# Staged query/key halves placed by DMA, with re-aliased setup and input buffers and a new order of the max passes

A Trainium2 kernel in raw Bass, reviewed for correctness before it was run.

## The reference

~~~python
import numpy as np
import jax
import jax.numpy as jnp
def _softmax(x, axis=-1):
    return jax.nn.softmax(x, axis=axis)
def _gelu(x):
    return jax.nn.gelu(x, approximate=True)
def _silu(x):
    return jax.nn.silu(x)
def _sigmoid(x):
    return jax.nn.sigmoid(x)
def _layernorm(x, axis=-1, eps=1e-5):
    m = jnp.mean(x, axis=axis, keepdims=True)
    v = jnp.var(x, axis=axis, keepdims=True)
    return (x - m) / jnp.sqrt(v + eps)
def _scatter_add(tgt, idx, src, axis=0):
    return tgt.at[idx].add(src)
def _segment_sum(src, seg, n):
    return jax.ops.segment_sum(src, seg, n)
kernel_name = 'mk_conv_seq_d1_conv_nhwc512_08b3f2'
def setup_inputs(seed: int = 0):
    np.random.seed(seed)
    _w = jnp.asarray
    def _rec_inputs():
        import jax
        import jax.numpy as jnp
        _gk = jax.random.key(seed)
        x = 7.22e-05 + 1 * jax.random.normal(jax.random.fold_in(_gk, 1), (16, 32, 32, 512), jnp.float32)
        return x
    x = _rec_inputs()
    def _L0_conv_setup():
        import jax, jax.numpy as jnp
        import numpy as np
        CH = 512
        HEADS = 8
        HEAD_CH = 64
        HIDDEN = HEADS * HEAD_CH
        GROUPS = 32
        EPS = 1e-05
        def group_norm(x, scale, offset):
            b, h, w, c = x.shape
            xg = x.reshape(b, h, w, GROUPS, c // GROUPS)
            mean = jnp.mean(xg, axis=(1, 2, 4), keepdims=True)
            var = jnp.var(xg, axis=(1, 2, 4), keepdims=True)
            xg = (xg - mean) * jax.lax.rsqrt(var + EPS)
            return xg.reshape(b, h, w, c) * scale + offset
        key = jax.random.key(seed)
        ks = jax.random.split(key, 6)
        x = jax.random.normal(ks[0], (16, 32, 32, CH), dtype=jnp.float32)
        gn_scale = jnp.ones((CH,), dtype=jnp.float32)
        gn_offset = jnp.zeros((CH,), dtype=jnp.float32)
        w_qkv = jax.random.normal(ks[1], (CH, 3 * HIDDEN), dtype=jnp.float32) * 0.02
        w_out = jax.random.normal(ks[2], (HIDDEN, CH), dtype=jnp.float32) * 0.02
        b_out = jax.random.normal(ks[3], (CH,), dtype=jnp.float32) * 0.02
        return {'x': x, 'gn_scale': gn_scale, 'gn_offset': gn_offset, 'w_qkv': w_qkv, 'w_out': w_out, 'b_out': b_out}
    _L0_conv_all = _L0_conv_setup()
    _L0_conv_in = {k: v for k, v in _L0_conv_all.items() if k in ('gn_scale', 'gn_offset', 'w_qkv', 'w_out', 'b_out', )}
    del _L0_conv_all
    return {
        "x": x,
        "L0_conv_gn_scale": _L0_conv_in["gn_scale"],
        "L0_conv_gn_offset": _L0_conv_in["gn_offset"],
        "L0_conv_w_qkv": _L0_conv_in["w_qkv"],
        "L0_conv_w_out": _L0_conv_in["w_out"],
        "L0_conv_b_out": _L0_conv_in["b_out"],
    }
def reference(x, L0_conv_gn_scale, L0_conv_gn_offset, L0_conv_w_qkv, L0_conv_w_out, L0_conv_b_out):
    import jax
    import jax.numpy as jnp
    def _L0_conv_ref(x, gn_scale, gn_offset, w_qkv, w_out, b_out):
        import jax, jax.numpy as jnp
        import numpy as np
        CH = 512
        HEADS = 8
        HEAD_CH = 64
        HIDDEN = HEADS * HEAD_CH
        GROUPS = 32
        EPS = 1e-05
        def group_norm(x, scale, offset):
            b, h, w, c = x.shape
            xg = x.reshape(b, h, w, GROUPS, c // GROUPS)
            mean = jnp.mean(xg, axis=(1, 2, 4), keepdims=True)
            var = jnp.var(xg, axis=(1, 2, 4), keepdims=True)
            xg = (xg - mean) * jax.lax.rsqrt(var + EPS)
            return xg.reshape(b, h, w, c) * scale + offset
        b, h, w, c = x.shape
        n = h * w
        xn = jax.nn.silu(group_norm(x, gn_scale, gn_offset))
        qkv = jnp.einsum('bxyc,cd->bxyd', xn, w_qkv)
        q, k, v = jnp.split(qkv, 3, axis=-1)
        def to_heads(a):
            a = a.reshape(b, n, HEADS, HEAD_CH)
            return jnp.transpose(a, (0, 2, 3, 1))
        q, k, v = (to_heads(q), to_heads(k), to_heads(v))
        q = q * HEAD_CH ** (-0.5)
        sim = jnp.einsum('bhdi,bhdj->bhij', q, k)
        attn = jax.nn.softmax(sim, axis=-1)
        out = jnp.einsum('bhij,bhdj->bhid', attn, v)
        out = jnp.transpose(out, (0, 2, 1, 3)).reshape(b, (h_ := h), w, HIDDEN) if False else jnp.transpose(out, (0, 2, 1, 3)).reshape(b, h, w, HIDDEN)
        out = jnp.einsum('bxyd,dc->bxyc', out, w_out) + b_out
        return out + x
    def _gn(v, G=32, eps=1e-5):
        B_, H_, W_, C_ = v.shape
        g = v.reshape(B_, H_, W_, G, C_ // G)
        m = jnp.mean(g, axis=(1, 2, 4), keepdims=True)
        s = jnp.var(g, axis=(1, 2, 4), keepdims=True)
        return ((g - m) / jnp.sqrt(s + eps)).reshape(v.shape)
    def _ln_c(v, eps=1e-6):
        m = jnp.mean(v, axis=-1, keepdims=True)
        s = jnp.var(v, axis=-1, keepdims=True)
        return (v - m) / jnp.sqrt(s + eps)
    def _ln_t(v, eps=1e-5):
        m = jnp.mean(v, axis=-1, keepdims=True)
        s = jnp.var(v, axis=-1, keepdims=True)
        return (v - m) / jnp.sqrt(s + eps)
    def _to_tokens(v):
        B_, H_, W_, C_ = v.shape
        return v.reshape(B_, H_ * W_, C_)
    def _from_tokens(t, like):
        return t.reshape(like.shape)
    x = _L0_conv_ref(x, L0_conv_gn_scale, L0_conv_gn_offset, L0_conv_w_qkv, L0_conv_w_out, L0_conv_b_out)
    return x
_drawn_inputs = setup_inputs
def setup_inputs(seed=0):
    import zlib
    import numpy as np
    out = dict(_drawn_inputs(seed))
    spreads = {'L0_conv_gn_scale': (1.0, 0.6), 'L0_conv_gn_offset': (0.0, 0.742)}
    factors = {'L0_conv_b_out': 3.014}
    for name, (base, spread) in spreads.items():
        noise = np.random.default_rng([zlib.crc32(name.encode()), seed]).standard_normal(out[name].shape)
        drawn = base * np.exp(spread * noise) if base else spread * noise
        out[name] = jnp.asarray(drawn.astype(out[name].dtype))
    for name, factor in factors.items():
        out[name] = (out[name] * factor).astype(out[name].dtype)
    return out
~~~

## The kernel before

This version passed the check below.

Parts that the change does not touch are left out, as marked.

~~~python
import numpy as np
import concourse.bass as bass
from concourse import mybir
from contextlib import ExitStack
F32, F16, I32 = mybir.dt.float32, mybir.dt.float16, mybir.dt.int32
ACT = mybir.ActivationFunctionType
ALU = mybir.AluOpType
AX = mybir.AxisListType
P = 128
B, TOK, CH = 16, 1024, 512
HEADS, HD = 8, 64
GROUP = 16
EPS = 1e-5
CC = CH // P
TB = TOK // P
HALF = 512
VW = 130
LO = HD + 1
PV_COLS = 3 * (LO + HD) + LO
UNITS = 64
TOP = 2.0 ** 14
ROWC = 2.0 ** 15
SHIFT_UP = 8 * float(np.log(2.0))
EXPONENT = 0x7F800000
RSQRT_GUESS = float(0x5F3759DF)
NEWTON = 3
NORMED_MAX = float(GROUP * TOK) ** 0.5
Q_SCALE, K_SCALE, V_SCALE = 3, 4, 5
DVE_STEPS = 7
MAX_PER_W = [3, 2, 3, 2, 3, 2, 1, 0]
def head_slot(pair, hh):
    return (pair % 2) * 2 + hh
def rows_of(hh):
    return slice(hh * HD, hh * HD + HD)
def v_slot(head):
    return head + 4 if head < 4 else head - 4
def top_uses(step, u, last=False):
# ... lines 38 to 45 left out
SIDE = [
    {0: "qk", 2: "qk", 4: "qk", 6: "qk", 1: "ot", 3: "ot", 5: "ot", 7: "ot",
     8: "out", 10: "out", 12: "out", 14: "out", 15: "out"},
    {0: "qk", 2: "qk", 4: "qk", 6: "qk", 1: "xt", 3: "xt", 5: "xt", 7: "xt", 8: "xt", 9: "xt", 10: "xt",
     11: "xt", 12: "out", 13: "out", 14: "out"},
    {0: "ot", 1: "ot", 2: "mean", 3: "qk", 4: "var", 5: "qk", 6: "qk", 7: "qk", 12: "v", 13: "v", 14: "v",
     15: "v"},
    {0: "qk", 2: "qk", 4: "qk", 6: "qk", 1: "ot", 3: "ot", 8: "v", 10: "v", 12: "v", 14: "v"},
]
OT_PAIRS = [(2, 3), (), (0,), (1,)]
SPLIT = ("qk", "v", "out")
def side_uses(step, u, first=False, last=False):
    kind = SIDE[step].get(u)
    if kind is None:
        return []
    n = sum(k == kind for at, k in SIDE[step].items() if at < u)
    if kind == "qk":
        return [] if last and step == 3 else [("qk", (step + 1) % 4, "qk"[n % 2], n // 2)]
    if kind == "ot":
# ... lines 65 to 72 left out
def side_before(step, u, first=False, last=False):
    if u > 0:
        return side_uses(step, u - 1, first, last)
    return side_uses(step - 1, 15, first, last) if step > 0 else []
def follows_split(step, u, first=False, last=False):
    return any(use[0] in SPLIT for use in side_before(step, u, first, last))
def image_of(use, b, step):
# ... lines 80 to 84 left out
def image_before(use, b, step, u):
    return image_of(use, b, step if u > 0 else step - 1)
PROLOGUE = ([("xt", t) for t in range(TB)] + [("mean", 0), ("var", 0)]
            + [("qk", 0, "qk"[i % 2], i // 2) for i in range(4)] + [("v", t) for t in range(TB)])
TOP_PROLOGUE = [("max", 0, 0, i // 2, i % 2) for i in range(16)] + [("shift", 0, 0, 0), ("shift", 0, 0, 1)]
EPILOGUE = [("ot", pair, half) for pair in (2, 3) for half in (0, 1)] + [("out", t) for t in range(TB)]
IMAGE_USES = [x for s in range(4) for u in range(16) for x in side_uses(s, u)]
HI_PARTS = {"qk": 2, "v": 1, "ot": 1}
class Count:
    PER_IMAGE = {"side": len(IMAGE_USES), "hi": sum(HI_PARTS.get(x[0], 0) for x in IMAGE_USES),
                 "top": HEADS * 18, "heads": HEADS}
    def __init__(self, side=0, hi=0, top=0, heads=0, mark=None):
        self.side, self.hi, self.top, self.heads, self.top_bank = side, hi, top, heads, 0
        self.mark = dict(mark or {"qk": 0, "v": 0, "ot": 0})
    def passed(self, use):
        if use[0] in ("max", "shift"):
            self.top = self.top + 1
            self.top_bank = 1 - self.top_bank
            if use[0] == "shift" and use[3] == 1:
                self.heads = self.heads + 1
            return
        self.side = self.side + 1
        self.hi = self.hi + HI_PARTS.get(use[0], 0)
        if use[0] in self.mark:
            self.mark[use[0]] = self.side
    def later(self, images):
        n = {name: images * per for name, per in self.PER_IMAGE.items()}
        then = Count(self.side + n["side"], self.hi + n["hi"], self.top + n["top"], self.heads + n["heads"],
                     {kind: at + n["side"] for kind, at in self.mark.items()})
        then.top_bank = self.top_bank
        return then
def wait(eng, sem, count):
    if not isinstance(count, int) or count > 0:
        eng.wait_ge(sem, count)
def conv_attention(nc, x, gamma, beta, w_qkv, w_out, b_out, out):
    x_blocks = x.rearrange("b h w c -> (b h w) c").rearrange("(n p) c -> n p c", p=P)
    out_blocks = out.rearrange("b h w c -> (b h w) c").rearrange("(n p) c -> n p c", p=P)
    ctx = ExitStack()
    with ctx:
        def sb(name, shape, dt):
            return ctx.enter_context(nc.sbuf_tensor(name, shape, dt))
        def ps(name, shape, dt):
            return ctx.enter_context(nc.psum_tensor(name, shape, dt))
        def sem(name):
            return ctx.enter_context(nc.semaphore(name))
# ... lines 130 to 142 left out
        tot = sb("tot", [P, 8], F32)
        cns = sb("cns", [P, 4], F32)
        absg = sb("absg", [P, CC], F32)
        absb = sb("absb", [P, CC], F32)
        bound = sb("bound", [P, CC], F32)
        bound16 = sb("bound16", [P, CC], F16)
        x_in = sb("x_in", [P, 2, CH], F32)
        work = sb("work", [P, 6 * TOK], F32)
        xT = work[:, 0:4 * TOK].rearrange("p (c n) -> p c n", c=CC)
        z = work[:, 4 * TOK:5 * TOK]
        th = work[:, 5 * TOK:6 * TOK]
        st = sb("st", [P, CC, 12], F32)
        mv = sb("mv", [P, CC, 2], F32)
        gn = sb("gn", [P, 16, CC], F32)
        gmean, dev, dev2, vd, veps, half_v, three_halves, half_bits, root, a_c, ma_c, b_c, ah, bh, az, bz = (
            gn[:, i, :] for i in range(16))
        nt = sb("nt", [P, 2, CC], F32)
        xn = sb("xn", [P, 2, CC, TOK], F16)
        K1 = sb("K1", [P, 4, TOK], F16)
        K2 = sb("K2", [P, 4, TOK], F16)
        Q1 = sb("Q1", [P, 4, TOK], F16)
        Q2 = sb("Q2", [P, 4, TOK], F16)
        V = sb("V", [P, TB, 12, VW], F16)
        mx = sb("mx", [P, 2, TB, 2], F32)
        mx8 = sb("mx8", [P, TB], F32)
        ms = sb("ms", [P, 2, TB], F16)
        P32 = sb("P32", [P, 2, 2 * HALF], F32)
        Ph = sb("Ph", [P, 4, 2 * HALF], F16)
        Pl = sb("Pl", [P, 4, 2 * HALF], F16)
        pv_sum = sb("pv_sum", [P, 2, 4, LO + HD], F32)
        den = sb("den", [P, 2, 4], F32)
        O32 = sb("O32", [P, 2, TB, P], F32)
        OT = sb("OT", [P, 2, CC, TOK], F16)
        res = sb("res", [P, 4, CH], F32)
        w_stage = work[:, :].rearrange("p (c n) -> p c n", c=CC)
        wo_stage = P32[:, :, :].rearrange("p a b -> p (a b)").rearrange("p (c n) -> p c n", c=CC)
        w_abs = xn[:, :, :, :].rearrange("p a c n -> p (a c n)")[:, 0:CC * 3 * CH].rearrange(
            "p (c n) -> p c n", c=CC)
        ST = ps("ST", [P, 2, 2 * HALF], F32)
        PV = ps("PV", [P, 512], F32)
        SD = ps("SD", [P, 512], F32)
        TP = ps("TP", [P, 2, 512], F32)
# ... lines 185 to 192 left out
        setup_done = sem("setup_done")
        x_loaded = [sem(f"x_loaded{i}") for i in range(2)]
        res_loaded = [sem(f"res_loaded{i}") for i in range(4)]
        res_biased = sem("res_biased")
        stored = [sem(f"stored{i}") for i in range(4)]
        side_filled = sem("side_filled")
        side_hi = sem("side_hi")
        side_drained = sem("side_drained")
        top_filled = sem("top_filled")
        top_drained = sem("top_drained")
        bn_done = sem("bn_done")
        chan_stats = sem("chan_stats")
        dve_step = sem("dve_step")
# ... lines 206 to 218 left out
        lo_dve = sem("lo_dve")
        lo_pool = sem("lo_pool")
        pv_done = sem("pv_done")
        pv_out = sem("pv_out")
        den_ready = sem("den_ready")
        o_normed = sem("o_normed")
        block = ctx.enter_context(nc.Block())
        @block.sync
        def _(sp):
            sp.dma_start(w_stage, w_qkv.rearrange("(c p) n -> p c n", p=P)).then_inc(w_loaded, 16)
            sp.dma_start(wo_stage, w_out.rearrange("(c p) n -> p c n", p=P)).then_inc(w_loaded, 16)
            sp.dma_start(gam[:], gamma.rearrange("(c p) -> p c", p=P), allow_slow_non_contiguous=True).then_inc(w_loaded, 16)
            sp.dma_start(bet[:], beta.rearrange("(c p) -> p c", p=P), allow_slow_non_contiguous=True).then_inc(w_loaded, 16)
            sp.dma_start(bias[:], b_out.rearrange("(o c) -> o c", o=1).to_broadcast([P, CH])
                         ).then_inc(w_loaded, 16)
            def load_x(image, t, filled):
                src = x_blocks[bass.ds(sp.snap(image * TB + t), 1)].rearrange("o p c -> p (o c)")
                wait(sp, side_filled, filled)
                sp.dma_start(x_in[:, t % 2, :], src).then_inc(x_loaded[t % 2], 16)
            def load_res(image, t):
                src = x_blocks[bass.ds(sp.snap(image * TB + t), 1)].rearrange("o p c -> p (o c)")
                wait(sp, stored[t % 4], 32 * image + 16 * (t // 4))
                sp.dma_start(res[:, t % 4, :], src).then_inc(res_loaded[t % 4], 16)
            def store(image, t, drained):
                dst = out_blocks[bass.ds(sp.snap(image * TB + t), 1)].rearrange("o p c -> p (o c)")
                wait(sp, side_drained, drained)
                sp.dma_start(dst, res[:, t % 4, :]).then_inc(stored[t % 4], 16)
            def step(b, s, cnt, first=False, last=False):
                filled = []
                if s == 2:
                    for t in range(4):
                        load_res(b, t)
                for u in range(16):
                    for use in side_uses(s, u, first, last):
# ... lines 253 to 257 left out
                        if use[0] == "out":
                            store(b - 1, use[1], cnt.side)
                            if use[1] < 4:
                                load_res(b - 1, use[1] + 4)
                    if s == 0 and u == 9 and not last:
                        load_x(b + 1, 0, cnt.side)
                        load_x(b + 1, 1, cnt.side)
            cnt = Count()
            for use in PROLOGUE:
                cnt.passed(use)
                if use[0] == "xt":
                    load_x(0, use[1], use[1] - 1)
            step(0, 0, cnt, first=True)
            step(0, 1, cnt, first=True)
            with sp.Fori(0, B - 2) as b:
                now = cnt.later(b)
                step(b, 2, now)
                step(b, 3, now)
                step(b + 1, 0, now)
# ... lines 277 to 288 left out
            for t in range(4):
                sp.wait_ge(stored[t], 32 * B)
        @block.gpsimd
        def _(pool):
# ... lines 293 to 326 left out
            def add_bias(image, t):
                pool.wait_ge(res_loaded[t % 4], 32 * image + 16 * (t // 4) + 16)
                nc.gpsimd.tensor_tensor(res[:, t % 4, :], res[:, t % 4, :], bias[:], ALU.add
                                        ).then_inc(res_biased, 1)
            def low_probs(b, v):
                pool.wait_ge(exp_done, UNITS * b + v + 1)
                wait(pool, pv_done, UNITS * b + v - 3)
                nc.gpsimd.tensor_tensor(Pl[:, v % 4, :], P32[:, v % 2, :], Ph[:, v % 4, :], ALU.subtract
                                        ).then_inc(lo_pool, 1)
# ... lines 336 to 342 left out
            LATE_BIAS = {(0, 12): 4, (0, 14): 5, (0, 15): 6, (1, 2): 7}
# ... lines 344 to 377 left out
        def _(act):
            act.wait_ge(setup_done, 1)
            def side(use, image, cnt):
                if use[0] in HI_PARTS:
                    act.wait_ge(side_filled, cnt.side + 1)
                if use[0] == "qk":
                    _, pair, which, half = use
                    dst, col = (Q1, Q_SCALE) if which == "q" else (K1, K_SCALE)
                    for hh in range(2):
                        r = rows_of(hh)
                        nc.scalar.activation(dst[r, head_slot(pair, hh), bass.ts(half, HALF)], SD[r, :],
                                             ACT.Identity, scale=sc[r, col:col + 1]).then_inc(side_hi, 1)
                if use[0] == "v":
                    wait(act, v_moved, image)
                    nc.scalar.activation(V[:, use[1], 4:12, 0:HD],
                                         SD[:].rearrange("p (h d) -> p h d", d=HD), ACT.Identity,
                                         scale=sc[:, V_SCALE:V_SCALE + 1]).then_inc(side_hi, 1)
                if use[0] == "ot":
                    _, pair, half = use
                    nc.scalar.activation(OT[:, 0, pair, bass.ts(half, HALF)], SD[:], ACT.Copy
                                         ).then_inc(side_hi, 1)
                cnt.passed(use)
            def silu_parts(image, c):
                act.wait_ge(coef_ready, image + 1)
                wait(act, xn_f32, 4 * image + c)
                nc.scalar.activation(z, xT[:, c, :], ACT.Identity, scale=az[:, c:c + 1], bias=bz[:, c:c + 1])
                nc.scalar.activation(th, xT[:, c, :], ACT.Tanh, scale=ah[:, c:c + 1], bias=bh[:, c:c + 1]
                                     ).then_inc(silu_ready, 1)
            def exponentials(b, v):
                act.wait_ge(scores_ready, UNITS * b + v + 1)
                if v % 2 == 0:
                    wait(act, lo_dve, 32 * b + v // 2)
                else:
                    wait(act, lo_pool, 32 * b + v // 2)
                nc.scalar.activation(P32[:, v % 2, :], ST[:, v % 2, :], ACT.Exp, scale=cns[:, 0:1])
                wait(act, pv_done, UNITS * b + v - 3)
                nc.scalar.activation(Ph[:, v % 4, :], ST[:, v % 2, :], ACT.Exp, scale=cns[:, 0:1]
                                     ).then_inc(exp_done, 1)
            def sums_out(b, half):
                act.wait_ge(pv_done, UNITS * b + 4 * half + 4)
                wait(act, o_normed, 16 * b + half - 1)
                nc.scalar.activation(pv_sum[:, half % 2].rearrange("p q c -> p (q c)")[:, 0:PV_COLS],
                                     PV[:, 0:PV_COLS], ACT.Copy).then_inc(pv_out, 1)
# ... lines 421 to 453 left out
        def _(dve):
            steps = [0]
            def then(ins):
                steps[0] += 1
                ins.then_inc(setup_step, 1)
                dve.wait_ge(setup_step, steps[0])
            def scale_of(dst, inverse, size):
                n = size.shape[1]
                then(nc.vector.tensor_scalar(size, size, 1e-30, None, ALU.max))
                then(nc.vector.tensor_scalar(pw[:, 0:n].bitcast(I32), size.bitcast(I32), EXPONENT, None,
                                             ALU.bitwise_and))
                then(nc.vector.tensor_scalar(inverse, pw[:, 0:n], 1.0 / TOP, None, ALU.mult))
                then(nc.vector.reciprocal(dst, inverse))
            nc.vector.memset(V[:], 1.0)
            nc.vector.memset(K2[:], ROWC)
            nc.vector.memset(three_halves, 1.5)
            dve.wait_ge(const_ready, 5)
            nc.vector.tensor_copy(ident16[:], ident32[:])
            dve.wait_ge(w_loaded, 16 * 5)
            then(nc.vector.tensor_reduce(red[:, 0:1], w_stage, AX.XY, ALU.max, apply_absolute_value=True))
            then(nc.vector.tensor_reduce(red[:, 1:2], wo_stage, AX.XY, ALU.max, apply_absolute_value=True))
            then(nc.vector.scalar_tensor_tensor(out=absg[:], in0=gam[:], scalar=-1.0, in1=gam[:],
# ... lines 476 to 478 left out
            then(nc.vector.scalar_tensor_tensor(out=bound[:], in0=absg[:], scalar=NORMED_MAX, in1=absb[:],
                                                op0=ALU.mult, op1=ALU.add))
            nc.vector.tensor_reduce(red[:, 2:3], bound[:], AX.X, ALU.max).then_inc(maxima_in, 1)
            dve.wait_ge(maxima_out, 1)
            scale_of(sc[:, 0:3], inv[:, 0:3], top[:, 0:3])
            then(nc.vector.tensor_scalar(wq[:, 0], w_stage, sc[:, 0:1], None, ALU.mult))
            then(nc.vector.scalar_tensor_tensor(out=wq[:, 1], in0=w_stage, scalar=sc[:, 0:1], in1=wq[:, 0],
                                                op0=ALU.mult, op1=ALU.subtract))
            then(nc.vector.tensor_scalar(wo[:, 0], wo_stage, sc[:, 1:2], None, ALU.mult))
            then(nc.vector.scalar_tensor_tensor(out=wo[:, 1], in0=wo_stage, scalar=sc[:, 1:2], in1=wo[:, 0],
                                                op0=ALU.mult, op1=ALU.subtract))
            then(nc.vector.scalar_tensor_tensor(out=w_abs, in0=wq[:, 0], scalar=-1.0, in1=wq[:, 0],
                                                op0=ALU.mult, op1=ALU.max))
            nc.vector.tensor_scalar(bound16[:], bound[:], sc[:, 2:3], None, ALU.mult).then_inc(bound_in, 1)
            dve.wait_ge(bound_out, 1)
            for i in range(3):
                then(nc.vector.tensor_reduce(top[:, 3 + i:4 + i], bound_psum[:, i, :], AX.X, ALU.max))
            scale_of(sc[:, 3:6], inv[:, 3:6], top[:, 3:6])
            then(nc.vector.tensor_scalar(tot[:, 0:3], inv[:, 3:6], inv[:, 0:1], inv[:, 2:3], ALU.mult, ALU.mult))
# ... lines 498 to 502 left out
            def side(use, image, cnt):
                kind = use[0]
                dve.wait_ge(side_filled, cnt.side + 1)
                if kind in HI_PARTS:
                    dve.wait_ge(side_hi, cnt.hi + 1)
                if kind == "qk":
                    _, pair, which, half = use
                    cols = bass.ts(half, HALF)
                    for hh in range(2):
                        r, other, slot = rows_of(hh), rows_of(1 - hh), head_slot(pair, hh)
                        hi, lo, col = ((Q1[r, slot, cols], Q2[r, slot, cols], Q_SCALE) if which == "q" else
                                       (K1[r, slot, cols], K1[other, slot, cols], K_SCALE))
                        if hh == 1:
                            dve.wait_ge(side_hi, cnt.hi + 2)
                        low = nc.vector.scalar_tensor_tensor(out=lo, in0=SD[r, :], scalar=sc[r, col:col + 1],
                                                             in1=hi, op0=ALU.mult, op1=ALU.subtract)
                    low.then_inc(side_drained, 1)
                    for hh in range(2):
                        r, other, slot = rows_of(hh), rows_of(1 - hh), head_slot(pair, hh)
                        if which == "q":
                            nc.vector.tensor_copy(Q1[other, slot, cols], Q1[r, slot, cols])
                        else:
                            nc.vector.tensor_copy(K2[r, slot, cols], K1[r, slot, cols])
                if kind == "v":
                    wait(dve, v_moved, image)
                    nc.vector.scalar_tensor_tensor(
                        out=V[:, use[1], 4:12, LO:LO + HD], in0=SD[:].rearrange("p (h d) -> p h d", d=HD),
                        scalar=sc[:, V_SCALE:V_SCALE + 1], in1=V[:, use[1], 4:12, 0:HD],
                        op0=ALU.mult, op1=ALU.subtract).then_inc(side_drained, 1)
                if kind == "ot":
                    _, pair, half = use
                    cols = bass.ts(half, HALF)
                    nc.vector.tensor_tensor(OT[:, 1, pair, cols], SD[:], OT[:, 0, pair, cols],
                                            ALU.subtract).then_inc(side_drained, 1)
                if kind == "out":
                    dve.wait_ge(res_biased, TB * image + use[1] + 1)
                    nc.vector.scalar_tensor_tensor(out=res[:, use[1] % 4, :], in0=SD[:],
                                                   scalar=cns[:, 1:2], in1=res[:, use[1] % 4, :],
                                                   op0=ALU.mult, op1=ALU.add).then_inc(side_drained, 1)
                if kind == "xt":
                    wait(dve, xn_lo, CC * image)
                    wait(dve, xn_hi, CC * image)
                    nc.vector.tensor_copy(xT[:, :, bass.ts(use[1], P)],
                                          SD[:].rearrange("p (c n) -> p c n", c=CC)
                                          ).then_inc(side_drained, 1)
                if kind == "mean":
                    n = DVE_STEPS * image
                    nc.vector.tensor_copy(gmean, SD[:, 0:CC]).then_inc(side_drained, 1)
                    dve.wait_ge(side_drained, cnt.side + 1)
                    nc.vector.tensor_tensor(dev, mv[:, :, 0], gmean, ALU.subtract).then_inc(dve_step, 1)
                    dve.wait_ge(dve_step, n + 1)
                    nc.vector.tensor_tensor(dev2, dev, dev, ALU.mult).then_inc(dve_step, 1)
                    dve.wait_ge(dve_step, n + 2)
                    nc.vector.tensor_tensor(vd, dev2, mv[:, :, 1], ALU.add).then_inc(dev_ready, 1)
                if kind == "var":
                    n = DVE_STEPS * image + 2
                    nc.vector.tensor_scalar(veps, SD[:, 0:CC], EPS, None, ALU.add
                                            ).then_inc(side_drained, 1)
                    dve.wait_ge(side_drained, cnt.side + 1)
                    nc.vector.tensor_scalar(half_v, veps, 0.5, None, ALU.mult)
                    nc.vector.tensor_scalar(half_bits.bitcast(I32), veps.bitcast(I32), 1, None,
# ... lines 564 to 567 left out
                cnt.passed(use)
            def shifts(hh, cnt):
                dve.wait_ge(top_drained, cnt.top)
                nc.vector.tensor_reduce(mx8[:], mx[:, hh], AX.X, ALU.max).then_inc(mx8_ready, 1)
                dve.wait_ge(mx8_ready, cnt.heads + 1)
                nc.vector.tensor_scalar(ms[:, hh, :], mx8[:], cns[:, 3:4], -1.0 / (HD * ROWC),
                                        ALU.subtract, ALU.mult).then_inc(shift_ready, 1)
            def top_use(use, cnt):
                dve.wait_ge(top_filled, cnt.top + 1)
                if use[0] == "max":
                    _, pair, hh, qb, kh = use
                    nc.vector.reduce_max(mx[:, hh, qb, kh:kh + 1], TP[:, cnt.top_bank], AX.X).then_inc(top_drained, 1)
                else:
                    _, pair, hh, half = use
# ... lines 582 to 587 left out
            def channel_stats(image, i, cnt):
                dve.wait_ge(side_drained, cnt.side)
                c, half = i // 2, i % 2
                stats = nc.vector.bn_stats(st[:, c, 6 * half:6 * half + 6], xT[:, c, bass.ts(half, HALF)])
# ... lines 592 to 598 left out
            def coefficients(image):
# ... lines 600 to 604 left out
                dve.wait_ge(dve_step, n + 2)
                nc.vector.tensor_tensor(b_c, bet[:], ma_c, ALU.subtract).then_inc(dve_step, 1)
                dve.wait_ge(dve_step, n + 3)
                nc.vector.tensor_scalar(ah, a_c, 0.5, None, ALU.mult)
                nc.vector.tensor_scalar(bh, b_c, 0.5, None, ALU.mult).then_inc(dve_step, 1)
                dve.wait_ge(dve_step, n + 4)
                nc.vector.tensor_scalar(az, ah, sc[:, 2:3], None, ALU.mult)
                nc.vector.tensor_scalar(bz, bh, sc[:, 2:3], None, ALU.mult).then_inc(coef_ready, 1)
            def silu(image, c):
                dve.wait_ge(silu_ready, CC * image + c + 1)
# ... lines 615 to 617 left out
                nc.vector.tensor_copy(xn[:, 0, c, :], xT[:, c, :]).then_inc(xn_hi, 1)
            def low_probs(b, v):
                dve.wait_ge(exp_done, UNITS * b + v + 1)
                wait(dve, pv_done, UNITS * b + v - 3)
                nc.vector.tensor_tensor(Pl[:, v % 4, :], P32[:, v % 2, :], Ph[:, v % 4, :], ALU.subtract
                                        ).then_inc(lo_dve, 1)
            def sums(b, half):
                dve.wait_ge(pv_out, 16 * b + half + 1)
                nc.vector.reciprocal(den[:, half % 2, :], pv_sum[:, half % 2, :, HD])
                nc.vector.tensor_tensor(pv_sum[:, half % 2, 0:3, 0:HD], pv_sum[:, half % 2, 0:3, 0:HD],
                                        pv_sum[:, half % 2, 0:3, LO:LO + HD], ALU.add).then_inc(den_ready, 1)
            def move_v(b, cnt):
                wait(dve, pv_done, UNITS * b)
                dve.wait_ge(side_drained, cnt.side)
                nc.vector.tensor_copy(V[:, :, 0:4, :], V[:, :, 8:12, :]).then_inc(v_moved, 1)
            def step(b, s, cnt, first=False, last=False):
                for u in range(16):
                    v = 16 * s + u
                    for use in side_before(s, u, first, last):
                        side(use, image_before(use, b, s, u), cnt)
                    tops = top_uses(s, u, last)
                    if v % 2 == 1 and follows_split(s, u, first, last):
                        low_probs(b, v - 1)
                    for use in tops[0:1]:
                        top_use(use, cnt)
                    if v % 2 == 1 and not follows_split(s, u, first, last):
                        low_probs(b, v - 1)
                    for use in tops[1:]:
                        top_use(use, cnt)
                    if v % 4 == 1 and not (first and v == 1):
                        sums(b, v // 4 - 1)
                    if s == 0 and u == 7:
                        move_v(b, cnt)
                    if s == 1 and u >= 12 and not last:
# ... lines 652 to 691 left out
        def _(pe):
            pe.wait_ge(bound_in, 1)
            for i in range(3):
                for c in range(CC):
# ... lines 696 to 698 left out
            last_mm.then_inc(bound_out, 1)
            pe.wait_ge(setup_done, 1)
            PASSES = [(c, i, j) for c in range(CC) for i, j in ((0, 0), (0, 1), (1, 0))]
            def three_passes(stationary, moving, part):
# ... lines 703 to 705 left out
                return ins
            def top_use(use, cnt):
                bank = cnt.top_bank
                wait(pe, top_drained, cnt.top - 1)
                if use[0] == "max":
                    _, pair, hh, qb, kh = use
                    r, slot = rows_of(hh), head_slot(pair, hh)
                    if qb == kh == 0:
                        wait(pe, side_drained, cnt.mark["qk"])
                    ins = nc.tensor.matmul(TP[:, bank], Q1[r, slot, bass.ts(qb, P)], K1[r, slot, bass.ts(kh, HALF)],
                                           start=True, stop=True)
                else:
                    _, pair, hh, half = use
                    pe.wait_ge(shift_ready, cnt.heads + 1)
                    for i in range(4):
                        qb = 4 * half + i
                        ins = nc.tensor.matmul(TP[:, bank, bass.ts(i, P)], ms[:, hh, qb:qb + 1].to_broadcast([P, P]),
                                               ident16[:], start=True, stop=True)
                ins.then_inc(top_filled, 1)
                cnt.passed(use)
            def side(use, image, cnt, part=None):
                kind = use[0]
                if part != 1:
                    wait(pe, side_drained, cnt.side)
                if kind in ("qk", "v") and part != 1:
                    pe.wait_ge(xn_lo, CC * (image + 1))
                if kind == "qk":
                    _, pair, which, half = use
# ... lines 734 to 739 left out
                if kind == "out":
                    if part != 1:
                        pe.wait_ge(side_drained, cnt.mark["ot"])
                    ins = three_passes(lambda i, c: OT[:, i, c, bass.ts(use[1], P)],
                                       lambda j, c: wo[:, j, c, :], part)
                if part == 0:
                    return
                if kind == "ot":
                    _, pair, half = use
                    pe.wait_ge(o_normed, 16 * image + 4 * (pair + 1))
                    for i in range(4):
                        ins = nc.tensor.transpose(SD[:, bass.ts(i, P)], O32[:, pair % 2, 4 * half + i, :],
                                                  ident32[:])
                if kind == "xt":
                    t = use[1]
                    pe.wait_ge(x_loaded[t % 2], 16 * (TB // 2 * image + t // 2 + 1))
                    for c in range(CC):
                        ins = nc.tensor.transpose(SD[:, bass.ts(c, P)], x_in[:, t % 2, bass.ts(c, P)],
                                                  ident32[:])
                if kind == "mean":
                    pe.wait_ge(chan_stats, image + 1)
                    ins = nc.tensor.matmul(SD[:, 0:CC], group_mean[:], mv[:, :, 0], start=True, stop=True)
                if kind == "var":
                    pe.wait_ge(dev_ready, image + 1)
                    ins = nc.tensor.matmul(SD[:, 0:CC], group_mean[:], vd, start=True, stop=True)
                ins.then_inc(side_filled, 1)
                cnt.passed(use)
            def scores(b, v, i, cnt):
                head, q, kp = v // 8, v // 4 % 2, v % 4
                slot = head_slot(head // 2, head % 2)
                if i == 0:
                    if v % 8 == 0:
                        pe.wait_ge(top_drained, cnt.top)
                    wait(pe, exp_done, UNITS * b + v - 1)
                kb = bass.ts(2 * kp + i, P)
                dst = ST[:, v % 2, bass.ts(i, HALF)]
                nc.tensor.matmul(dst, K1[:, slot, kb], Q1[:, slot, bass.ts(q, HALF)], start=True, stop=False)
                ins = nc.tensor.matmul(dst, K2[:, slot, kb], Q2[:, slot, bass.ts(q, HALF)], start=False,
                                       stop=True)
                if i == 1:
                    ins.then_inc(scores_ready, 1)
            def times_v(b, v, i, cnt):
                head, kp = v // 8, v % 4
                if i == 0:
                    pe.wait_ge(exp_done, UNITS * b + v + 1)
                    if v % 2 == 0:
                        pe.wait_ge(lo_dve, 32 * b + v // 2 + 1)
                    else:
                        pe.wait_ge(lo_pool, 32 * b + v // 2 + 1)
                    if kp == 0:
                        wait(pe, pv_out, 16 * b + v // 4)
                    if v == 0:
                        pe.wait_ge(side_drained, cnt.mark["v"])
                    if v == 32:
                        pe.wait_ge(v_moved, b + 1)
                kb = 2 * kp + i
                for qb in range(4):
# ... lines 797 to 807 left out
                if i == 1:
                    ins.then_inc(pv_done, 1)
            def step(b, s, cnt, first=False, last=False):
                for u in range(16):
                    v = 16 * s + u
                    sides, tops = side_uses(s, u, first, last), top_uses(s, u, last)
                    before = (b, v - 2) if v >= 2 else (b - 1, UNITS + v - 2)
                    scores(b, v, 0, cnt)
                    scores(b, v, 1, cnt)
                    late = follows_split(s, u, first, last)
                    if not late:
                        for use in tops[0:1]:
                            top_use(use, cnt)
                    if not (first and v < 2):
                        times_v(*before, 0, cnt)
                        times_v(*before, 1, cnt)
                    if late:
                        for use in tops[0:1]:
                            top_use(use, cnt)
                    for use in sides:
                        if use[0] in SPLIT:
                            side(use, image_of(use, b, s), cnt, part=0)
                    for use in tops[1:2]:
                        top_use(use, cnt)
                    for use in sides:
                        side(use, image_of(use, b, s), cnt, part=1 if use[0] in SPLIT else None)
                    for use in tops[2:]:
                        top_use(use, cnt)
            cnt = Count()
            for use in PROLOGUE:
                side(use, 0, cnt)
            for use in TOP_PROLOGUE:
                top_use(use, cnt)
# ... lines 841 to 858 left out
_INS = ["x", "L0_conv_gn_scale", "L0_conv_gn_offset", "L0_conv_w_qkv", "L0_conv_w_out", "L0_conv_b_out"]
def kernel(**inputs):
# ... lines 861 to 864 left out
    for name in _INS:
        a = np.ascontiguousarray(inputs[name])
        arrays[f"in_{name}"] = a
        args.append(nc.dram_tensor(f"in_{name}", a.shape, mybir.dt.from_np(a.dtype), kind="ExternalInput").ap())
    args.append(nc.dram_tensor("out_0", (B, 32, 32, CH), F32, kind="ExternalOutput").ap())
# ... lines 870 to 872 left out
~~~

## The change

The scaled query and key halves of a head pair are now produced once, over all 128 partitions, into `QK_hi` and `QK_lo`. Twelve SBUF-to-SBUF DMAs per pair then place them into `Q1`, `Q2`, `K1` and `K2`, which takes the copies and half-height operations off ScalarE and VectorE. The max matmuls read the staged `QK_hi` directly, and score matmuls wait for a per-head `placed` semaphore. To make room, `x_in` shares bytes with `z` and the staged qkv weights share bytes with `V`, whose ones column is set after the weights are consumed. The max and shift passes are also rearranged around the PV matmuls and the low-part subtraction.

~~~diff
--- before.py
+++ after.py
@@ -19,8 +19,9 @@
 PV_COLS = 3 * (LO + HD) + LO
 UNITS = 64
 TOP = 2.0 ** 14
 ROWC = 2.0 ** 15
+PLACED = 6 * 16
 SHIFT_UP = 8 * float(np.log(2.0))
 EXPONENT = 0x7F800000
 RSQRT_GUESS = float(0x5F3759DF)
 NEWTON = 3
@@ -52,8 +53,11 @@
      15: "v"},
     {0: "qk", 2: "qk", 4: "qk", 6: "qk", 1: "ot", 3: "ot", 8: "v", 10: "v", 12: "v", 14: "v"},
 ]
 OT_PAIRS = [(2, 3), (), (0,), (1,)]
+TOPS_AHEAD = [[1, 0], [2, 2]]
+TOP_PLACES = [[(1, 1, 2), (1, 1, 2)], [(2, 2, 2), (2, 2, 2)]]
+LAST_QK = [max(u for u, kind in uses.items() if kind == "qk") for uses in SIDE]
 SPLIT = ("qk", "v", "out")
 def side_uses(step, u, first=False, last=False):
     kind = SIDE[step].get(u)
     if kind is None:
@@ -88,11 +92,11 @@
             + [("qk", 0, "qk"[i % 2], i // 2) for i in range(4)] + [("v", t) for t in range(TB)])
 TOP_PROLOGUE = [("max", 0, 0, i // 2, i % 2) for i in range(16)] + [("shift", 0, 0, 0), ("shift", 0, 0, 1)]
 EPILOGUE = [("ot", pair, half) for pair in (2, 3) for half in (0, 1)] + [("out", t) for t in range(TB)]
 IMAGE_USES = [x for s in range(4) for u in range(16) for x in side_uses(s, u)]
-HI_PARTS = {"qk": 2, "v": 1, "ot": 1}
+HI_PARTS = ("qk", "v", "ot")
 class Count:
-    PER_IMAGE = {"side": len(IMAGE_USES), "hi": sum(HI_PARTS.get(x[0], 0) for x in IMAGE_USES),
+    PER_IMAGE = {"side": len(IMAGE_USES), "hi": sum(x[0] in HI_PARTS for x in IMAGE_USES),
                  "top": HEADS * 18, "heads": HEADS}
     def __init__(self, side=0, hi=0, top=0, heads=0, mark=None):
         self.side, self.hi, self.top, self.heads, self.top_bank = side, hi, top, heads, 0
         self.mark = dict(mark or {"qk": 0, "v": 0, "ot": 0})
@@ -103,9 +107,9 @@
             if use[0] == "shift" and use[3] == 1:
                 self.heads = self.heads + 1
             return
         self.side = self.side + 1
-        self.hi = self.hi + HI_PARTS.get(use[0], 0)
+        self.hi = self.hi + (use[0] in HI_PARTS)
         if use[0] in self.mark:
             self.mark[use[0]] = self.side
     def later(self, images):
         n = {name: images * per for name, per in self.PER_IMAGE.items()}
@@ -145,20 +149,22 @@
         absg = sb("absg", [P, CC], F32)
         absb = sb("absb", [P, CC], F32)
         bound = sb("bound", [P, CC], F32)
         bound16 = sb("bound16", [P, CC], F16)
-        x_in = sb("x_in", [P, 2, CH], F32)
         work = sb("work", [P, 6 * TOK], F32)
         xT = work[:, 0:4 * TOK].rearrange("p (c n) -> p c n", c=CC)
         z = work[:, 4 * TOK:5 * TOK]
         th = work[:, 5 * TOK:6 * TOK]
+        x_in = z.rearrange("p (t c) -> p t c", t=2)
         st = sb("st", [P, CC, 12], F32)
         mv = sb("mv", [P, CC, 2], F32)
         gn = sb("gn", [P, 16, CC], F32)
         gmean, dev, dev2, vd, veps, half_v, three_halves, half_bits, root, a_c, ma_c, b_c, ah, bh, az, bz = (
             gn[:, i, :] for i in range(16))
         nt = sb("nt", [P, 2, CC], F32)
         xn = sb("xn", [P, 2, CC, TOK], F16)
+        QK_hi = sb("QK_hi", [P, 2, 2, TOK], F16)
+        QK_lo = sb("QK_lo", [P, 2, TOK], F16)
         K1 = sb("K1", [P, 4, TOK], F16)
         K2 = sb("K2", [P, 4, TOK], F16)
         Q1 = sb("Q1", [P, 4, TOK], F16)
         Q2 = sb("Q2", [P, 4, TOK], F16)
@@ -173,9 +179,10 @@
         den = sb("den", [P, 2, 4], F32)
         O32 = sb("O32", [P, 2, TB, P], F32)
         OT = sb("OT", [P, 2, CC, TOK], F16)
         res = sb("res", [P, 4, CH], F32)
-        w_stage = work[:, :].rearrange("p (c n) -> p c n", c=CC)
+        w_stage = V[:, :, :, :].rearrange("p t h c -> p (t h c)")[:, 0:2 * CC * 3 * CH].bitcast(F32).rearrange(
+            "p (c n) -> p c n", c=CC)
         wo_stage = P32[:, :, :].rearrange("p a b -> p (a b)").rearrange("p (c n) -> p c n", c=CC)
         w_abs = xn[:, :, :, :].rearrange("p a c n -> p (a c n)")[:, 0:CC * 3 * CH].rearrange(
             "p (c n) -> p c n", c=CC)
         ST = ps("ST", [P, 2, 2 * HALF], F32)
@@ -195,8 +202,9 @@
         res_loaded = [sem(f"res_loaded{i}") for i in range(4)]
         res_biased = sem("res_biased")
         stored = [sem(f"stored{i}") for i in range(4)]
         side_filled = sem("side_filled")
+        placed = [sem(f"placed{i}") for i in range(2)]
         side_hi = sem("side_hi")
         side_drained = sem("side_drained")
         top_filled = sem("top_filled")
         top_drained = sem("top_drained")
@@ -221,8 +229,11 @@
         pv_done = sem("pv_done")
         pv_out = sem("pv_out")
         den_ready = sem("den_ready")
         o_normed = sem("o_normed")
+        def wait_placed(eng, pairs):
+            for hh in range(2):
+                wait(eng, placed[hh], PLACED * pairs)
         block = ctx.enter_context(nc.Block())
         @block.sync
         def _(sp):
             sp.dma_start(w_stage, w_qkv.rearrange("(c p) n -> p c n", p=P)).then_inc(w_loaded, 16)
@@ -242,8 +253,17 @@
             def store(image, t, drained):
                 dst = out_blocks[bass.ds(sp.snap(image * TB + t), 1)].rearrange("o p c -> p (o c)")
                 wait(sp, side_drained, drained)
                 sp.dma_start(dst, res[:, t % 4, :]).then_inc(stored[t % 4], 16)
+            def place(pair, cnt):
+                sp.wait_ge(side_drained, cnt.mark["qk"])
+                for hh in range(2):
+                    r, other, slot = rows_of(hh), rows_of(1 - hh), head_slot(pair, hh)
+                    q_hi, k_hi = QK_hi[r, pair % 2, 0, :], QK_hi[r, pair % 2, 1, :]
+                    for dst, src in ((Q1[r, slot, :], q_hi), (K1[r, slot, :], k_hi),
+                                     (Q1[other, slot, :], q_hi), (K1[other, slot, :], QK_lo[r, 1, :]),
+                                     (Q2[r, slot, :], QK_lo[r, 0, :]), (K2[r, slot, :], k_hi)):
+                        sp.dma_start(dst, src).then_inc(placed[hh], 16)
             def step(b, s, cnt, first=False, last=False):
                 filled = []
                 if s == 2:
                     for t in range(4):
@@ -261,13 +281,17 @@
                                 load_res(b - 1, use[1] + 4)
                     if s == 0 and u == 9 and not last:
                         load_x(b + 1, 0, cnt.side)
                         load_x(b + 1, 1, cnt.side)
+                    if u == LAST_QK[s] and not (last and s == 3):
+                        place((s + 1) % 4, cnt)
             cnt = Count()
             for use in PROLOGUE:
                 cnt.passed(use)
                 if use[0] == "xt":
                     load_x(0, use[1], use[1] - 1)
+                if use == ("qk", 0, "k", 1):
+                    place(0, cnt)
             step(0, 0, cnt, first=True)
             step(0, 1, cnt, first=True)
             with sp.Fori(0, B - 2) as b:
                 now = cnt.later(b)
@@ -381,13 +405,12 @@
                 if use[0] in HI_PARTS:
                     act.wait_ge(side_filled, cnt.side + 1)
                 if use[0] == "qk":
                     _, pair, which, half = use
-                    dst, col = (Q1, Q_SCALE) if which == "q" else (K1, K_SCALE)
-                    for hh in range(2):
-                        r = rows_of(hh)
-                        nc.scalar.activation(dst[r, head_slot(pair, hh), bass.ts(half, HALF)], SD[r, :],
-                                             ACT.Identity, scale=sc[r, col:col + 1]).then_inc(side_hi, 1)
+                    wait_placed(act, 4 * image + pair - 1)
+                    i, col = (0, Q_SCALE) if which == "q" else (1, K_SCALE)
+                    nc.scalar.activation(QK_hi[:, pair % 2, i, bass.ts(half, HALF)], SD[:], ACT.Identity,
+                                         scale=sc[:, col:col + 1]).then_inc(side_hi, 1)
                 if use[0] == "v":
                     wait(act, v_moved, image)
                     nc.scalar.activation(V[:, use[1], 4:12, 0:HD],
                                          SD[:].rearrange("p (h d) -> p h d", d=HD), ACT.Identity,
@@ -463,9 +486,8 @@
                 then(nc.vector.tensor_scalar(pw[:, 0:n].bitcast(I32), size.bitcast(I32), EXPONENT, None,
                                              ALU.bitwise_and))
                 then(nc.vector.tensor_scalar(inverse, pw[:, 0:n], 1.0 / TOP, None, ALU.mult))
                 then(nc.vector.reciprocal(dst, inverse))
-            nc.vector.memset(V[:], 1.0)
             nc.vector.memset(K2[:], ROWC)
             nc.vector.memset(three_halves, 1.5)
             dve.wait_ge(const_ready, 5)
             nc.vector.tensor_copy(ident16[:], ident32[:])
@@ -486,8 +508,9 @@
                                                 op0=ALU.mult, op1=ALU.subtract))
             then(nc.vector.tensor_scalar(wo[:, 0], wo_stage, sc[:, 1:2], None, ALU.mult))
             then(nc.vector.scalar_tensor_tensor(out=wo[:, 1], in0=wo_stage, scalar=sc[:, 1:2], in1=wo[:, 0],
                                                 op0=ALU.mult, op1=ALU.subtract))
+            nc.vector.memset(V[:, :, :, HD:LO], 1.0)
             then(nc.vector.scalar_tensor_tensor(out=w_abs, in0=wq[:, 0], scalar=-1.0, in1=wq[:, 0],
                                                 op0=ALU.mult, op1=ALU.max))
             nc.vector.tensor_scalar(bound16[:], bound[:], sc[:, 2:3], None, ALU.mult).then_inc(bound_in, 1)
             dve.wait_ge(bound_out, 1)
@@ -507,23 +530,13 @@
                     dve.wait_ge(side_hi, cnt.hi + 1)
                 if kind == "qk":
                     _, pair, which, half = use
                     cols = bass.ts(half, HALF)
-                    for hh in range(2):
-                        r, other, slot = rows_of(hh), rows_of(1 - hh), head_slot(pair, hh)
-                        hi, lo, col = ((Q1[r, slot, cols], Q2[r, slot, cols], Q_SCALE) if which == "q" else
-                                       (K1[r, slot, cols], K1[other, slot, cols], K_SCALE))
-                        if hh == 1:
-                            dve.wait_ge(side_hi, cnt.hi + 2)
-                        low = nc.vector.scalar_tensor_tensor(out=lo, in0=SD[r, :], scalar=sc[r, col:col + 1],
-                                                             in1=hi, op0=ALU.mult, op1=ALU.subtract)
-                    low.then_inc(side_drained, 1)
-                    for hh in range(2):
-                        r, other, slot = rows_of(hh), rows_of(1 - hh), head_slot(pair, hh)
-                        if which == "q":
-                            nc.vector.tensor_copy(Q1[other, slot, cols], Q1[r, slot, cols])
-                        else:
-                            nc.vector.tensor_copy(K2[r, slot, cols], K1[r, slot, cols])
+                    wait_placed(dve, 4 * image + pair)
+                    i, col = (0, Q_SCALE) if which == "q" else (1, K_SCALE)
+                    nc.vector.scalar_tensor_tensor(out=QK_lo[:, i, cols], in0=SD[:], scalar=sc[:, col:col + 1],
+                                                   in1=QK_hi[:, pair % 2, i, cols], op0=ALU.mult,
+                                                   op1=ALU.subtract).then_inc(side_drained, 1)
                 if kind == "v":
                     wait(dve, v_moved, image)
                     nc.vector.scalar_tensor_tensor(
                         out=V[:, use[1], 4:12, LO:LO + HD], in0=SD[:].rearrange("p (h d) -> p h d", d=HD),
@@ -635,15 +648,15 @@
                     v = 16 * s + u
                     for use in side_before(s, u, first, last):
                         side(use, image_before(use, b, s, u), cnt)
                     tops = top_uses(s, u, last)
-                    if v % 2 == 1 and follows_split(s, u, first, last):
+                    late = follows_split(s, u, first, last)
+                    ahead = TOPS_AHEAD[u % 8 == 7][late]
+                    for use in tops[:ahead]:
+                        top_use(use, cnt)
+                    if v % 2 == 1:
                         low_probs(b, v - 1)
-                    for use in tops[0:1]:
-                        top_use(use, cnt)
-                    if v % 2 == 1 and not follows_split(s, u, first, last):
-                        low_probs(b, v - 1)
-                    for use in tops[1:]:
+                    for use in tops[ahead:]:
                         top_use(use, cnt)
                     if v % 4 == 1 and not (first and v == 1):
                         sums(b, v // 4 - 1)
                     if s == 0 and u == 7:
@@ -708,12 +721,13 @@
                 bank = cnt.top_bank
                 wait(pe, top_drained, cnt.top - 1)
                 if use[0] == "max":
                     _, pair, hh, qb, kh = use
-                    r, slot = rows_of(hh), head_slot(pair, hh)
+                    r = rows_of(hh)
                     if qb == kh == 0:
                         wait(pe, side_drained, cnt.mark["qk"])
-                    ins = nc.tensor.matmul(TP[:, bank], Q1[r, slot, bass.ts(qb, P)], K1[r, slot, bass.ts(kh, HALF)],
+                    ins = nc.tensor.matmul(TP[:, bank], QK_hi[r, pair % 2, 0, bass.ts(qb, P)],
+                                           QK_hi[r, pair % 2, 1, bass.ts(kh, HALF)],
                                            start=True, stop=True)
                 else:
                     _, pair, hh, half = use
                     pe.wait_ge(shift_ready, cnt.heads + 1)
@@ -769,8 +783,9 @@
                 slot = head_slot(head // 2, head % 2)
                 if i == 0:
                     if v % 8 == 0:
                         pe.wait_ge(top_drained, cnt.top)
+                        pe.wait_ge(placed[head % 2], PLACED * (4 * b + head // 2 + 1))
                     wait(pe, exp_done, UNITS * b + v - 1)
                 kb = bass.ts(2 * kp + i, P)
                 dst = ST[:, v % 2, bass.ts(i, HALF)]
                 nc.tensor.matmul(dst, K1[:, slot, kb], Q1[:, slot, bass.ts(q, HALF)], start=True, stop=False)
@@ -814,25 +829,24 @@
                     before = (b, v - 2) if v >= 2 else (b - 1, UNITS + v - 2)
                     scores(b, v, 0, cnt)
                     scores(b, v, 1, cnt)
                     late = follows_split(s, u, first, last)
-                    if not late:
-                        for use in tops[0:1]:
-                            top_use(use, cnt)
+                    place = TOP_PLACES[u % 8 == 7][late]
+                    for use in tops[:place[0]]:
+                        top_use(use, cnt)
                     if not (first and v < 2):
                         times_v(*before, 0, cnt)
                         times_v(*before, 1, cnt)
-                    if late:
-                        for use in tops[0:1]:
-                            top_use(use, cnt)
+                    for use in tops[place[0]:place[1]]:
+                        top_use(use, cnt)
                     for use in sides:
                         if use[0] in SPLIT:
                             side(use, image_of(use, b, s), cnt, part=0)
-                    for use in tops[1:2]:
+                    for use in tops[place[1]:place[2]]:
                         top_use(use, cnt)
                     for use in sides:
                         side(use, image_of(use, b, s), cnt, part=1 if use[0] in SPLIT else None)
-                    for use in tops[2:]:
+                    for use in tops[place[2]:]:
                         top_use(use, cnt)
             cnt = Count()
             for use in PROLOGUE:
                 side(use, 0, cnt)
~~~

## The check

The check is the build for the chip, then a run in the instruction-level simulator with its race detector on. The run must end, and the outputs must be finite and agree with the reference within bounds. The ways it can end:

A. it passes
B. a data race: two accesses to the same memory (SBUF, PSUM or DRAM) that nothing orders, a PSUM bank conflict among them
C. a semaphore race: a wait that different increments can meet, or an increment or clear that is not ordered with a wait and can change what the wait sees
D. deadlock or hang: instructions wait on each other for ever, whether the build finds the cycle, the simulator stops, or the run times out
E. NaN or inf turns up in an output or on the way
F. wrong values: finite, but they differ from the reference by more than the check allows
G. a read of memory that was never written or still holds another tile's data, or an access out of bounds
H. the build refuses the kernel: no space, an operand or instruction that the hardware rules do not allow, or a check of the builder such as low-precision accumulation
I. the chip stops the program with an error

## The review, before the run

**QK_hi reuse.** Let g = 4·image + pair. ScalarE writes pair g after `wait_placed(act, 4 * image + pair - 1)`, so the DMAs of pair g-2, the last user of that parity, have landed. PE's max reads of pair g-2 end in the first half of step g-2. They precede the `side_filled` that ScalarE awaits. Safe.

**QK_lo reuse.** It has one buffer. VectorE waits `4 * image + pair`, so place(g-1) is complete. Safe.

**placed counts.** Six DMAs of 16 give 96 per head and pair. SP issues place(g) after `side_drained` reaches `cnt.mark["qk"]`, and those drains awaited 96·g on both semaphores. Only one pair is ever in flight, so no wait can be met by a later pair's increments. PE waits 96·(4b + head//2 + 1), which matches. The final step 3 has neither qk nor place.

**Q1/K1/Q2/K2 overwrite.** place(g) hits the slots of pair g-2. Its scores precede step g-1's `side_filled`, which leads to the drain that SP awaits. Shifts should write the other 64 partitions of `Q2`, and the `ROWC` rows of `K2` stay untouched.

**hi counts.** One `side_hi` per qk now, on ScalarE, VectorE and in `PER_IMAGE`. Consistent.

**x_in over z.** ScalarE writes `z` after `coef_ready`, which follows every xt transpose. The next image's loads wait on a `side_filled` that comes after PE's `xn_lo` waits, hence after VectorE has read `z`. Safe.

**Top order.** TP alternates two banks. At u%8==7, PE issues the two shifts before PV and VectorE drains both before `low_probs`. Within each head the shifts come last, after its maxes, on both sides. The first max of a pair, which waits for qk drains, falls at u%8==0, while `sums` falls at v%4==1. No cycle found.

**Space.** The visible tensors plus wq and wo come to about 206 KB per partition. The Trainium skill's "SBUF" page leaves about 208 KiB (212,992 bytes) usable. It fits narrowly.

**V over w_stage: least trust.** `w_stage` takes 2·4·3·512 = 12288 of `V`'s 8·12·130 = 12480 fp16 elements per partition. Order is fine: the new memset follows the last `w_stage` read, which `then` has waited for. Initialisation is the problem. `nc.vector.memset(V[:], 1.0)` became `nc.vector.memset(V[:, :, :, HD:LO], 1.0)`, which is column 64 only.

The v drains write columns 0:64 and 65:129 of slots 4 to 11. `VW` is 130, so column 129 now has no deliberate writer.

`move_v` still copies whole rows: `nc.vector.tensor_copy(V[:, :, 0:4, :], V[:, :, 8:12, :])`. Column 129 of block t, slot h sits at 1560·t + 130·h + 129. Most of these positions hold leftover weight bytes. They are odd positions, so each is the high half of an fp32 weight near 0.02, which is finite as fp16.

For t=7, slot 10 gives 12349 and slot 11 gives 12479. Both are past 12288, so neither the weight DMA nor any visible later write reaches them. The simulator fills such bytes with NaN. At step 0, u=7 of image 0, `move_v` reads them and writes NaN into `V[:, 7, 2, 129]` and `V[:, 7, 3, 129]`.

`PV_COLS` = 3·129 + 65 indicates that PE uses at most columns 0:129, so the final output would probably stay finite. The version survives only if nothing checks values on the way. The old full memset had hidden this pad column. Copying `0:LO + HD`, or setting column 129 too, would close it.

**Numerics.** The hi and lo values and the products are the same as before. Smaller doubts are the size-changing `bitcast(F32)` and adding a bool to a symbolic count.

A 26%, B 4%, C 2%, D 3%, E 39%, F 2%, G 20%, H 3%, I 1%

Forecast: E.

## The result

The version read memory that it had not written, or went out of bounds.

~~~text
RuntimeError: Attempt to read data for sbuf tensor V (id: 37) accessed memory that's partially uninitialized
~~~

## The repair

A later version passed the same check. Against the failing version:

~~~diff
--- before.py
+++ after.py
@@ -504,18 +504,19 @@
             dve.wait_ge(maxima_out, 1)
             scale_of(sc[:, 0:3], inv[:, 0:3], top[:, 0:3])
             then(nc.vector.tensor_scalar(wq[:, 0], w_stage, sc[:, 0:1], None, ALU.mult))
             then(nc.vector.scalar_tensor_tensor(out=wq[:, 1], in0=w_stage, scalar=sc[:, 0:1], in1=wq[:, 0],
                                                 op0=ALU.mult, op1=ALU.subtract))
             then(nc.vector.tensor_scalar(wo[:, 0], wo_stage, sc[:, 1:2], None, ALU.mult))
             then(nc.vector.scalar_tensor_tensor(out=wo[:, 1], in0=wo_stage, scalar=sc[:, 1:2], in1=wo[:, 0],
                                                 op0=ALU.mult, op1=ALU.subtract))
             nc.vector.memset(V[:, :, :, HD:LO], 1.0)
+            nc.vector.memset(V[:, :, :, VW - 1:VW], 0.0)
             then(nc.vector.scalar_tensor_tensor(out=w_abs, in0=wq[:, 0], scalar=-1.0, in1=wq[:, 0],
                                                 op0=ALU.mult, op1=ALU.max))
             nc.vector.tensor_scalar(bound16[:], bound[:], sc[:, 2:3], None, ALU.mult).then_inc(bound_in, 1)
             dve.wait_ge(bound_out, 1)
             for i in range(3):
                 then(nc.vector.tensor_reduce(top[:, 3 + i:4 + i], bound_psum[:, i, :], AX.X, ALU.max))
             scale_of(sc[:, 3:6], inv[:, 3:6], top[:, 3:6])
             then(nc.vector.tensor_scalar(tot[:, 0:3], inv[:, 3:6], inv[:, 0:1], inv[:, 2:3], ALU.mult, ALU.mult))
             then(nc.vector.tensor_scalar(cns[:, 0:1], tot[:, 0:1], tot[:, 1:2], HD ** -0.5, ALU.mult, ALU.mult))
~~~

## Why

**The lines.** The earlier version set the whole of `V` with `nc.vector.memset(V[:], 1.0)`. The change removed that line, because the bytes of `V` now hold the staged qkv weights during setup. It put `nc.vector.memset(V[:, :, :, HD:LO], 1.0)` after the last use of `w_stage`. With `HD = 64` and `LO = HD + 1`, the new memset covers column 64 only.

The weight DMA writes part of `V` as staging, and `move_v` fills slots 0 to 3 by copying. The v drains are the other visible writers. ScalarE writes `V[:, use[1], 4:12, 0:HD]`, columns 0 to 63. VectorE writes `V[:, use[1], 4:12, LO:LO + HD]`, columns 65 to 128. A row has `VW = 130` columns, so column 129 of slots 4 to 11 lost its only visible writer apart from that DMA.

**Why only some of the bytes are unwritten.** `w_stage` takes the first 2·4·3·512 = 12288 fp16 elements of each partition of `V`, and the weight DMA writes them. `V` has 8·12·130 = 12480, so the last 192 elements lie outside the staging area. They are block 7, slot 10 from column 68 on, and all of block 7, slot 11.

Column 129 of block t, slot h is at 1560·t + 130·h + 129:

- t = 7, h = 9 gives 12219, which the weight DMA wrote.
- t = 7, h = 10 gives 12349, which it did not reach.
- t = 7, h = 11 gives 12479, which it did not reach.

Every other column of those two rows gets the ones memset or the v drains of the prologue. Two elements per partition stay unwritten.

**The read.** `move_v` runs at `s == 0 and u == 7`, first for image 0. It copies whole rows: `nc.vector.tensor_copy(V[:, :, 0:4, :], V[:, :, 8:12, :])`. The source is 8·4·130 = 4160 elements per partition. All but elements 12349 and 12479 have been written, which agrees with "partially uninitialized" and with the tensor named, `V`.

**The repair.** It has one added line, `nc.vector.memset(V[:, :, :, VW - 1:VW], 0.0)`. It writes column 129 of every block and slot, the two missing elements among them. It stands beside the ones memset, after the last read of `w_stage`, so it does not destroy weights. Its column is disjoint from those the v drains write.

This is a cure for the undefined read: the bytes that `move_v` copies are now defined. It should not alter the result. `PV_COLS = 3 * (LO + HD) + LO` counts at most 129 columns per query block, 0 to 128, so the pad does not seem to enter any product. The rest of the hunk is context.

Narrowing `move_v` to columns `0:LO + HD` on both sides would also avoid the read; not run.

**What is not settled.** The message names the tensor but not the instruction. `move_v` is the visible reader that covers the two unwritten elements. The operands of `times_v` are in lines left out, so a read of the pad there is not excluded by the print. The repaired version's pass does show that the unwritten bytes were in column 129.

## On a chip

Probably no harm on a chip: `move_v` would copy stale bits from one pad column to another, and by `PV_COLS` the products seem to use columns 0 to 128 only. This rests on the code, with the `times_v` operands left out; the objection seen is the checker's, and nothing was run on a chip.

## The review in hindsight

The review found the cause: column 129 without a writer, the bound 12288, the elements 12349 and 12479, and `move_v` at u = 7 of image 0 as the reader. One of the two cures it named, setting column 129, is what the repair does. It chose the wrong letter, E at 39% over G at 20%.

The step that went wrong is "At step 0, u=7 of image 0, `move_v` reads them and writes NaN into" two other elements. It assumed that the copy would complete and that a later check on values would object. By the review's own trace, the read of unwritten bytes comes before any NaN can be written. A fault in the read is therefore the first one, and the tool reported the read itself as an access to uninitialised memory.

The line "The version survives only if nothing checks values on the way" made the same substitution. The question there was whether anything checks reads. The review also gave 26% to a pass although it had counted out an unwritten read and had closed it by no line.

## What to carry to other kernels

When a full memset is narrowed to the columns that matter, list every remaining reader of the tensor and compare its column range with the union of the writers, padding included. A whole-row copy reads the pad even if no product uses it. When a staging buffer shares the bytes, compare the two sizes as well: the staging DMA may initialise most of the pad and leave only the tail. In naming the failure, take the earliest event, which here is the refused read and not the value it would have carried.
